# A change to a kernel

A Trainium2 kernel in raw Bass. Each change is traced through the code before it is run; then its result is given, and at the end why.

## The inputs

From the reference program:

~~~python
kernel_name = 'mk_gnn_ffn_d2_gnn_r32_ca5d2a'
~~~

The reference program's inputs, by name, type and shape:

~~~text
x: float32 [3125, 256]
src: int32 [50000]
dst: int32 [50000]
edge_weight: float32 [50000]
L0_gnn_weight: float32 [256, 256]
L0_ffn_router_w: float32 [8, 256]
L0_ffn_w1: float32 [8, 682, 256]
L0_ffn_w2: float32 [8, 256, 682]
L0_ffn_w3: float32 [8, 682, 256]
L1_gnn_W: float32 [256, 256]
L1_gnn_b: float32 [256]
L1_ffn_gamma: float32 [256]
L1_ffn_beta: float32 [256]
L1_ffn_Wr: float32 [256, 8]
L1_ffn_br: float32 [8]
L1_ffn_W1: float32 [8, 256, 512]
L1_ffn_b1: float32 [8, 512]
L1_ffn_W2: float32 [8, 512, 256]
L1_ffn_b2: float32 [8, 256]
~~~

## The kernel

This version passes the check below. Parts that the changes do not touch are left out, as marked.

~~~python
import concourse.bass as bass
from concourse import mybir
from contextlib import ExitStack
FP32 = mybir.dt.float32
FP16 = mybir.dt.float16
BF16 = mybir.dt.bfloat16
I32 = mybir.dt.int32
U16 = mybir.dt.uint16
ALU = mybir.AluOpType
ACT = mybir.ActivationFunctionType
AX = mybir.AxisListType
P = 128
NODES, C = 3125, 256
EDGES = 50000
NT = 26
FULL = NODES // P
REST = NODES - FULL * P
ROWS = NT * P
NB = FULL + 1
EC = 392
PADKEY = NT * P
CHUNKS = 392
PAIRS = CHUNKS + NB - 1
RANK_AT = 6
GU = 16
HT = PAIRS // GU
BEHIND = 3
RING = 36
GS = 8
XB = 98
W2_EARLY = 6
CP = 152
SLOTS = P * CHUNKS
MID = 1600
SU = 4
DU = 14
E8 = 8
H0 = 682
H0C = 6
H0R = H0 - 5 * P
H1 = 512
TT = 56
TP = 4
XS = [2, 4]
XC = C + 8
LAG = 5
LATE = 2
FT = NT // TP
TR = NT - FT * TP
DIRECT = 24
PRE = 56
GP = (EC - PRE) // TT
EPS = 1e-5
BIG = 3.0e38
HALF = H0 // 2
CLAMPED = "table() limits the offsets to those of the last tile or expert before they are stored"
class Chain:
    def __init__(self, eng, sem):
        self.eng, self.sem, self.n, self.i, self.per, self.start = eng, sem, 0, None, 0, 0
    def __call__(self, ins, wait=True):
        ins.then_inc(self.sem, 1)
        self.n += 1
        if wait:
            self.sync()
    def at(self):
        if self.i is None:
            return self.n
        return self.i * self.per + (self.start + self.n)
    def sync(self, lag=0):
        self.eng.wait_ge(self.sem, self.at() - lag)
    def loop(self, count, per, body, lo=0, at_block=False):
        if lo == 0:
            body(0)
            lo = 1
        entry = self.n
        with (whole_block if at_block else plain_loop)(self.eng, lo, count) as i:
            self.n, self.i, self.per, self.start = 0, i, per, entry - lo * per
            body(i)
            assert self.n == per, (self.n, per)
            self.i, self.n = None, entry + (count - lo) * per
def after(eng, sem, value):
    if isinstance(value, int) and value <= 0:
        return
    eng.wait_ge(sem, value)
def whole_block(eng, lo, count):
    return eng.bass.Fori(lo, count, engines=bass.OrderedEngineSet([eng.engine]), head_slot={eng.engine: 0})
def turns(eng, count, body, peel=1, at_block=False):
    for i in range(peel):
        body(i)
    with (whole_block if at_block else plain_loop)(eng, peel, count) as i:
        body(i)
def plain_loop(eng, lo, count):
    return eng.Fori(lo, count)
def gnn_moe_program(nc, x_in, src, dst, edge_weight, w_gnn0, router0, w13_0, w2_0,
                    w_gnn1, b_gnn1, gamma, beta, wr1, br1, w1_1, b1_1, w2_1, b2_1, out):
    ctx = ExitStack()
    with ctx:
        def sb(name, shape, dt=FP32):
            return ctx.enter_context(nc.sbuf_tensor(name, shape, dt))
        def sem(name):
            return ctx.enter_context(nc.semaphore(name))
        def dram(name, shape):
            return nc.dram_tensor(name, shape, FP32, kind="Internal").ap()
        support_t = dram("support_t", (ROWS, C))
        u1_t = dram("u1_t", (ROWS, C))
        u2_t = dram("u2_t", (ROWS, C))
        xn_t = [dram("xn0_t", (ROWS, C)), dram("xn1_t", (ROWS, XC))]
        y_t = dram("y_t", (TT * P, C))
        acc_t = dram("acc_t", (ROWS, C))
        sorted_t = [dram("sorted0_t", (SLOTS, 3)), dram("sorted1_t", (SLOTS + EC, 2))]
        tables = [support_t, u1_t, u2_t]
        X = sb("X", [P, NT * C])
        A = sb("A", [P, NT * C])
        W = sb("W", [P, 34112])
        S = sb("S", [P, 6 * C])
        iota_f = sb("iota_f", [P, P])
        ident = sb("ident", [P, P])
        below = sb("below", [P, P])
        ones = sb("ones", [P, P])
        iota_h = sb("iota_h", [P, PAIRS], FP16)
        pcol = sb("pcol", [P, 1])
        low_s = [sb("low0", [P, PAIRS]), sb("low1", [P, PAIRS])]
        idx_s = [sb("idx0", [P, CHUNKS], I32), sb("idx1", [P, CHUNKS], I32)]
        wgt_s = sb("wgt_s", [P, PAIRS])
        goff_sb = sb("goff_sb", [97, PAIRS + 4], U16)
        goff = [goff_sb[0:1, :], goff_sb[32:33, :]]
        ring_at = [goff_sb[64:65, 0:PAIRS], goff_sb[96:97, 0:PAIRS]]
        due_sb = sb("due_sb", [33, PAIRS], U16)
        due = [due_sb[0:1, :], due_sb[32:33, :]]
        bucket_of = sb("bucket_of", [P, PAIRS], FP16)
        chunk_of = sb("chunk_of", [P, PAIRS], FP16)
        consts = sb("consts", [P, 7])
        block_rows, tail, spare_row = consts[:, 0:4], consts[:, 4:6], consts[:, 6:7]
        dinv = sb("dinv", [P, NT])
        dinv2 = sb("dinv2", [P, NT])
        mv = sb("mv", [P, NT, 2])
        rstd = sb("rstd", [P, NT])
        stats = S[:, 0:NT // 2 * 6].rearrange("p (t n) -> p t n", n=6)
        small = sb("small", [P, 192])
        x3 = X[:, :].rearrange("p (t c) -> p t c", c=C)
        a3 = A[:, :].rearrange("p (t c) -> p t c", c=C)
        ps = ctx.enter_context(nc.psum_tensor("ps", [P, 8, 512], FP32))
        def slots(area, at):
            return area[:, at:at + TP * C].rearrange("p (s c) -> p s c", s=TP)
        ot = slots(S, 0)
        exp_out = slots(S, 0)
        def earr(k):
            return X[:, k * EC:(k + 1) * EC]
        key_f, val_f, oth_f, wh_f, wm_f, wl_f, lane_f, chunk_f, pos_f, t1_f, t2_f = [earr(k) for k in range(11)]
        key_i, oth_i, t1_i, t2_i = [earr(k).bitcast(I32) for k in range(11, 15)]
        w_f = earr(15)
        assert 16 * EC <= NT * C
        words0 = X[:, 11 * EC:11 * EC + 3 * CP].rearrange("p (t w) -> p t w", w=3)
        back0 = X[:, 0:3 * CHUNKS].rearrange("p (t w) -> p t w", w=3)
        behind0 = X[0:NB - 1, 6 * EC:6 * EC + PAIRS]
        HOP0 = E8 * 2 * 2 * H0
        kept = W[:, HOP0 + RING * C + 4 * P:HOP0 + RING * C + 4 * P + 4 * EC]
        words1 = kept[:, 0:2 * EC].rearrange("p (t w) -> p t w", w=2)
        place1 = kept[:, 2 * EC:3 * EC].bitcast(I32)
        key1 = kept[:, 3 * EC:4 * EC]
        ta1, tb1, pos1 = [S[:, k * EC:(k + 1) * EC] for k in range(3)]
        behind1 = S[0:NB - 1, 0:PAIRS]
        oc = A[:, 0:SU * CHUNKS // 2].bitcast(BF16).rearrange("p (s n) -> p s n", s=SU)
        LO = SU * CHUNKS // 2
        Lh = A[:, LO:LO + SU * 2 * 64].bitcast(FP16).rearrange("p (s k n) -> p s k n", s=SU, k=2)
        LB = LO + SU * 2 * 64
        Lb = A[:, LB:LB + SU * 4 * 64].bitcast(BF16).rearrange("p (s k n) -> p s k n", s=SU, k=4)
        low_oh = S[:, 0:DU * 64].bitcast(BF16).rearrange("p (s n) -> p s n", s=DU)
        tile_oh = S[:, DU * 64:DU * 64 + DU * NT // 2].bitcast(BF16).rearrange("p (s n) -> p s n", s=DU)
        ZW = CHUNKS // 4
        zero = A[:, NT * C - ZW:NT * C]
        W13N = 2 * 2 * H0
        W2N = H0C * C
        W13 = W[:, 0:E8 * W13N]
        W2 = W[:, E8 * W13N:E8 * (W13N + W2N)]
        wg0 = S[:, TP * C:TP * C + 2 * C].rearrange("p (k n) -> p k n", k=2)
        rwT = sb("rwT", [P, 2, E8])
        x0 = W[:, E8 * (W13N + W2N) - NT * C:E8 * (W13N + W2N)].rearrange("p (t c) -> p t c", c=C)
        assert NT * C <= E8 * W2N
        in_bucket = W13[:, 0:NB * EC].rearrange("p (b t) -> p b t", b=NB)
        runs = W13[:, NB * EC:2 * NB * EC].rearrange("p (b t) -> p b t", b=NB)
        o = 0
        def wslice(n):
            nonlocal o
            o += n
            return W[:, o - n:o]
        W1b = wslice(E8 * 2 * H1)
        W2b = wslice(E8 * 4 * C)
        b1b = wslice(E8 * H1)
        b2b = wslice(E8 * C)
        wgT = wslice(2 * C).rearrange("p (k n) -> p k n", k=2)
        bg = wslice(C)
        gamT = wslice(2)
        betT = wslice(2)
        wr_s = wslice(2 * E8).rearrange("p (k n) -> p k n", k=2)
        br_s = wslice(E8)
        HOP1 = o
        rows1 = wslice(RING * C)
        oh1 = wslice(4 * P)
        rows0 = W[:, HOP0:HOP0 + RING * C]
        oh0 = W[:, HOP0 + RING * C:HOP0 + RING * C + 4 * P]
        hop_base = (HOP0, HOP1, HOP1)
        hop_rows = [r.rearrange("p (g c) -> p g c", g=RING) for r in (rows0, rows1, rows1)]
        hop_oh = [r.rearrange("p (g c) -> p g c", g=4) for r in (oh0, oh1, oh1)]
        def spread_space(area, at):
            takes = area[:, at:at + 4 * PAIRS].rearrange("p (k j) -> p k j", k=4)
            turned = area[:, at + 4 * PAIRS:at + 4 * PAIRS + 8 * P].rearrange("p (n k l) -> p n k l", n=2, k=4)
            return takes, turned
        spread_in = [spread_space(X, 1664), spread_space(W, 0)]
        key_c = [X[:, 4352:4352 + CHUNKS], S[:, 512:512 + CHUNKS]]
        wgt_c = X[:, 4744:4744 + CHUNKS]
        PA = 3072 + 2 * H0
        passed = [A[:, k * C:(k + 1) * C] for k in range(NT // 2)]
        U1_PARTS = ((0, NT // 2), (NT // 2, FT * TP), (FT * TP, NT))
        def all_tiles(area, at):
            return area[:, at:at + NT * C].rearrange("p (t c) -> p t c", c=C)
        assert 2 * TP * C + NT * C <= RING * C
        xn = [slots(A, PA), all_tiles(rows0, 0), a3, all_tiles(rows1, RING * C - NT * C)]
        u1 = all_tiles(rows1, 0)
        xT = [slots(A, PA + TP * C), slots(A, TP * C), slots(rows1, TP * C), slots(A, TP * C)]
        inv_lane = [A[:, k * NB * 64:(k + 1) * NB * 64].bitcast(FP16).rearrange("p (t n) -> p t n", t=NB) for k in range(2)]
        INV = P
        inv_tile = [S[:, INV + k * NB * TT // 2:INV + (k + 1) * NB * TT // 2].bitcast(FP16).rearrange("p (t n) -> p t n", t=NB)
                    for k in range(2)]
        xs = [[A[:, k * C:(k + 1) * C] for k in range(2)], [X[:, k * XC:(k + 1) * XC] for k in range(4)]]
        fT = A[:, 512:512 + C]
        sil = A[:, 768:768 + H0]
        hh = A[:, 1450:1450 + H0]
        hT = A[:, 2132:2132 + H0C * P]
        ys = [A[:, 2900:2900 + 2 * C].rearrange("p (s c) -> p s c", s=2),
              X[:, 4 * XC:4 * XC + 4 * C].rearrange("p (s c) -> p s c", s=4)]
        yg = A[:, 0:2 * TP * C].rearrange("p (s k c) -> p s k c", s=TP, k=2)
        keptA = A[:, 3412:3412 + 4 * EC]
        words1A = keptA[:, 0:2 * EC].rearrange("p (t w) -> p t w", w=2)
        place1A = keptA[:, 2 * EC:3 * EC].bitcast(I32)
        key1A = keptA[:, 3 * EC:4 * EC]
        back1 = A[:, 5000:5000 + 2 * CHUNKS].rearrange("p (t w) -> p t w", w=2)
        R = 5100
        lg = A[:, R:R + NT * E8].rearrange("p (t e) -> p t e", e=E8)
        pr = A[:, R + 208:R + 416].rearrange("p (t e) -> p t e", e=E8)
        ta = A[:, R + 416:R + 624].rearrange("p (t e) -> p t e", e=E8)
        tb = A[:, R + 624:R + 832].rearrange("p (t e) -> p t e", e=E8)
        MS = A[:, R + 832:R + 832 + 2 * NT * E8].rearrange("p (e c) -> p e c", e=E8)
        v1 = A[:, R + 1248:R + 1248 + NT]
        v2 = A[:, R + 1274:R + 1274 + NT]
        v3 = A[:, R + 1300:R + 1300 + NT]
        fpos = A[:, R + 1326:R + 1326 + 2 * NT]
        ft1 = A[:, R + 1378:R + 1378 + 2 * NT]
        ft2 = A[:, R + 1430:R + 1430 + 2 * NT]
        run = A[:, TP * C:TP * C + 2 * NT * E8]
# ... lines 251 to 268 left out
        dve_step = sem("dve_step")
# ... lines 270 to 309 left out
        sort_ready = [sem(f"sort{k}_ready") for k in range(2)]
        proj = [{n: sem(f"proj{k}_{n}") for n in ("xn", "tr", "xt", "mm", "ev")} for k in range(4)]
        support_out = [sem(f"support_out{s}") for s in range(2)]
        routed = sem("routed")
# ... lines 314 to 328 left out
        NI = NT // 2
        def tile(ap3, t):
            if isinstance(t, int):
                return ap3[:, t, :]
            return ap3[:, bass.ds(t, 1), :].rearrange("p a c -> p (a c)")
        def col(ap2, t):
            return ap2[:, bass.ds(t, 1)] if not isinstance(t, int) else ap2[:, t:t + 1]
        def stores_of(h):
            return 16 * (FT + (1 if h < TR // 2 else 0))
        ON_DVE, ON_PE, ON_SP = (mybir.EngineType.DVE,), (mybir.EngineType.PE,), (mybir.EngineType.SP,)
        def in_registers(engine, row, lo, n, most):
            part = row[0:1, lo:lo + n] if isinstance(lo, int) else row[0:1, bass.ds(lo, n)]
            _, regs = nc.values_load_multi_w_load_instructions(part, engines=engine, min_val=0, max_val=most,
                                                              skip_runtime_bounds_check_because=CLAMPED)
            return regs
        def dues_in_registers(engine, row, lo):
            part = row[0:1, lo:lo + 8] if isinstance(lo, int) else row[0:1, bass.ds(lo, 8)]
            _, regs = nc.values_load_multi_w_load_instructions(part, engines=engine, min_val=1, max_val=CHUNKS)
            return regs
        def placed_in(columns, g):
            return sum(16 for c in range(columns) if c // 4 % 4 == g)
        @block.sync
        def _(sp):
            def load_x(to):
                for half in range(2):
                    part = slice(half * NI * C, (half + 1) * NI * C)
                    sp.dma_start(to[:, part], x_in[:, part]).then_inc(x_half_loaded[half], 16)
# ... lines 356 to 365 left out
            def store_tiles(table, from_slots, ready, done):
                rows = table.rearrange("(t p) c -> p t c", p=P)[:, :, 0:C]
                def turn(i, halves=2):
                    for h in range(halves):
                        q = TP * i + 2 * h
                        sp.wait_ge(ready, q + 2)
                        sp.nop(nofuse=True)
                        sp.dma_start(rows[:, q:q + 2, :] if isinstance(q, int) else rows[:, bass.ds(q, 2), :],
                                     from_slots[:, 2 * h:2 * h + 2, :]).then_inc(done[h], 16)
                turns(sp, FT, turn)
                turn(FT, TR // 2)
            store_tiles(support_t, ot, proj[0]["ev"], support_out)
            def store_halves(m, k):
                rows = xn_t[m].rearrange("(t p) c -> p t c", p=P)[:, :, 0:C]
                for h in range(2):
                    sp.wait_ge(proj[k]["xn"], NI * (h + 1))
                    sp.dma_start(rows[:, h * NI:(h + 1) * NI, :], xn[k][:, h * NI:(h + 1) * NI, :]).then_inc(xn_stored[m][h], 16)
            sp.wait_ge(ranked[0], 1)
# ... lines 384 to 394 left out
            def pairs(h, lo, hi):
                def turn(i):
                    come = dues_in_registers(ON_SP, due[min(h, 1)], 8 * i)
                    for g in range(8):
                        sp.wait_ge(arrived[h], come[g])
                        sp.sem_inc(pair_ready[h], 1)
                if hi - lo == 1:
                    turn(lo)
                else:
                    with sp.Fori(lo, hi) as i:
                        turn(i)
            sp.wait_ge(chunks_ready, 1)
            pairs(0, 0, 1)
            sp.wait_ge(hops_mm[0], 1)
            load_x(X)
            pairs(0, 1, PAIRS // 8)
            sp.wait_ge(hops_added[0], PAIRS)
            sp.wait_ge(ranked[1], 1)
            sp.wait_ge(relu_added, 2)
            sp.dma_start(keptA, kept).then_inc(kept_loaded, 16)
            store_halves(0, 1)
            yr = y_t.rearrange("(t p) c -> t p c", p=P)
            def store_y(q, s):
                sp.wait_ge(ffn[0]["ys"], q + 1)
                sp.nop(nofuse=True)
                row = yr[q, :, :] if isinstance(q, int) else yr[bass.ds(q, 1), :, :].rearrange("t p c -> (t p) c")
                sp.dma_start(row, ys[0][:, s, :]).then_inc(ys_stored[s], 16)
            with sp.Fori(0, TT // 2) as i:
                for s in range(2):
                    store_y(2 * i + s, s)
            for g in range(4):
                sp.wait_ge(placed[1][g], placed_in(EC, g))
            sp.dma_start(back1, sorted_t[1][0:SLOTS, :].rearrange("(p n) w -> p n w", p=P)).then_inc(placed_back[1], 16)
            sp.wait_ge(ffn[0]["y"], TT)
            sp.dma_start(wgT, w_gnn1.rearrange("p (k n) -> p k n", k=2)).then_inc(gnn1_loaded, 16)
            sp.dma_start(bg, b_gnn1.rearrange("(a n) -> a n", a=1).to_broadcast([P, C])).then_inc(gnn1_loaded, 16)
            for k in range(2):
                sp.dma_start(gamT[:, k:k + 1], gamma[k * P:(k + 1) * P].rearrange("(p a) -> p a", a=1)).then_inc(gnn1_loaded, 16)
                sp.dma_start(betT[:, k:k + 1], beta[k * P:(k + 1) * P].rearrange("(p a) -> p a", a=1)).then_inc(gnn1_loaded, 16)
            sp.dma_start(wr_s, wr1.rearrange("(k p) e -> p k e", p=P)).then_inc(gnn1_loaded, 16)
            sp.dma_start(br_s, br1.rearrange("(a n) -> a n", a=1).to_broadcast([P, E8])).then_inc(gnn1_loaded, 16)
            for h in (1, 2):
                rows = tables[h].rearrange("(t p) c -> p t c", p=P)
                if h == 1:
                    for n, (lo, hi) in enumerate(U1_PARTS):
                        sp.wait_ge(hop_start[1], n + 1)
                        sp.dma_start(rows[:, lo:hi, :], u1[:, lo:hi, :]).then_inc(hop_table[1], 16)
                else:
                    sp.wait_ge(hops_added[1], PAIRS)
                    for half in range(2):
                        sp.dma_start(rows[:, half * NI:(half + 1) * NI, :], a3[:, half * NI:(half + 1) * NI, :]).then_inc(hop_table[2], 16)
                if h == 1:
                    W1v = W1b.rearrange("p (e k n) -> p e k n", e=E8, k=2)
                    W2v = W2b.rearrange("p (e k n) -> p e k n", e=E8, k=4)
                    sp.wait_ge(chunks_ready, 2)
                    pairs(1, 0, 1)
                    sp.wait_ge(hops_mm[1], 1)
                    for e in range(E8):
                        pairs(1, 5 * e + 1, 5 * e + 6)
                        sp.dma_start(W1v[:, e], w1_1[e].rearrange("(k p) n -> p k n", p=P)).then_inc(ffn1_loaded, 16)
                        sp.dma_start(W2v[:, e], w2_1[e].rearrange("(k p) n -> p k n", p=P)).then_inc(ffn1_loaded, 16)
                    sp.dma_start(b1b, b1_1.rearrange("(a e) n -> a (e n)", a=1).to_broadcast([P, E8 * H1])).then_inc(ffn1_loaded, 16)
                    sp.dma_start(b2b, b2_1.rearrange("(a e) n -> a (e n)", a=1).to_broadcast([P, E8 * C])).then_inc(ffn1_loaded, 16)
                    pairs(1, 5 * E8 + 1, PAIRS // 8)
                else:
                    pairs(2, 0, PAIRS // 8)
            acc_rows = acc_t.rearrange("(t p) c -> p t c", p=P)
            for half in range(2):
                sp.wait_ge(residual_ready, half + 1)
                sp.dma_start(acc_rows[:, half * NI:(half + 1) * NI, :], x3[:, half * NI:(half + 1) * NI, :]).then_inc(residual_stored, 16)
            store_halves(1, 3)
            sp.wait_ge(gates_ready, 1)
            sp.dma_start(xn_t[1].rearrange("(t p) c -> p t c", p=P)[:, :, C:XC], tb).then_inc(gates_stored, 16)
            sp.wait_ge(y_scattered, 16 * TT)
            flat_out = out.rearrange("r c -> (r c)").rearrange("(a n) -> a n", a=P)
            flat_acc = acc_t[0:NODES, :].rearrange("r c -> (r c)").rearrange("(a n) -> a n", a=P)
            sp.dma_start(flat_out, flat_acc).then_inc(out_done, 16)
            sp.wait_ge(out_done, 16)
            sp.wait_ge(sorted_zeroed, 32)
            for s in range(2):
                sp.wait_ge(support_out[s], stores_of(s))
                sp.wait_ge(ys_stored[s], 16 * TT // 2)
                for m in range(2):
                    sp.wait_ge(xn_stored[m][s], 16)
            sp.wait_ge(hop_table[1], 16 * len(U1_PARTS))
            sp.wait_ge(hop_table[2], 32)
        @block.gpsimd
        def _(pool):
            pool.iota(iota_f[:, :], [[1, P]], base=0, channel_multiplier=0, allow_small_or_imprecise_dtypes=True).then_inc(pool_step, 1)
            pool.iota(iota_h[:, :], [[1, PAIRS]], base=0, channel_multiplier=0, allow_small_or_imprecise_dtypes=True).then_inc(pool_step, 1)
            pool.iota(pcol[:, :], [[0, 1]], base=0, channel_multiplier=1, allow_small_or_imprecise_dtypes=True).then_inc(pool_step, 1)
            def hop(h):
                rows, edges = hop_rows[h], idx_s[0 if h == 0 else 1]
                for c in range(CHUNKS):
                    if c % 2 == 0:
                        after(pool, arrived[h], c + 2 - GS)
                        after(pool, hops_mm[h], c + 1 - RING + NB)
                    pool.indirect_dma_start(rows[:, c % RING, :], None, tables[h],
                                            bass.IndirectOffsetOnAxis(ap=edges[:, c:c + 1], axis=0)
                                            ).then_inc(row_gathered[c % GS], 16)
            def place(k, places, words, lo, hi):
                for c in range(lo, hi):
                    if c % 4 == 0:
                        after(pool, placed[k][c // 4 % 4], 64 * (c // 16))
                    pool.indirect_dma_start(sorted_t[k], bass.IndirectOffsetOnAxis(ap=places[:, c:c + 1], axis=0),
                                            words[:, c, :], None).then_inc(placed[k][c // 4 % 4], 16)
            def mixture_rows(m):
                pool.wait_ge(token_ready, m + 1)
                for h in range(2):
                    pool.wait_ge(xn_stored[m][h], 16)
                def rows_of_tile(q):
                    pool.indirect_dma_start(xs[m][q % XS[m]], None, xn_t[m],
                                            bass.IndirectOffsetOnAxis(ap=token_of[:, q:q + 1], axis=0)
                                            ).then_inc(xs_loaded[m][q % XS[m]], 16)
                def scatter(q):
                    pool.wait_ge(ffn[1]["ys"], q + 1)
                    after(pool, y_scattered, 16 * q)
                    pool.indirect_dma_start(acc_t, bass.IndirectOffsetOnAxis(ap=token_of[:, q:q + 1], axis=0),
                                            ys[1][:, q % XS[1], :], None, compute_op=ALU.add).then_inc(y_scattered, 16)
                if m == 0:
                    for q in range(TT):
                        after(pool, ffn[0]["tx"], q - 1)
                        rows_of_tile(q)
                        place(1, place1A, words1A, PRE + GP * q, PRE + GP * (q + 1))
                else:
                    pool.wait_ge(gates_stored, 16)
                    pool.wait_ge(residual_stored, 32)
                    for q in range(TT + LAG):
                        if q < TT:
                            after(pool, ffn[1]["tx"], q + 1 - XS[1])
                            after(pool, ffn[1]["gate"], q + 1 - XS[1])
                            rows_of_tile(q)
                        if q >= LAG:
                            scatter(q - LAG)
            def gather_y():
                for s in range(2):
                    pool.wait_ge(ys_stored[s], 16 * TT // 2)
                for t in range(NT):
                    after(pool, comb_used, t + 1 - TP)
                    for k in range(2):
                        pool.indirect_dma_start(yg[:, t % TP, k, :], None, y_t,
                                                bass.IndirectOffsetOnAxis(ap=gath_i[:, k, t:t + 1], axis=0)
                                                ).then_inc(y_gathered[t % TP], 16)
            pool.wait_ge(sorted_zeroed, 32)
            pool.wait_ge(ranked[0], 1)
            place(0, t2_i, words0, 0, CP)
            for s in range(2):
                pool.wait_ge(support_out[s], stores_of(s))
            pool.wait_ge(sort_ready[0], 1)
            hop(0)
            pool.wait_ge(ranked[1], 1)
            place(1, place1, words1, 0, DIRECT)
            pool.wait_ge(kept_loaded, 16)
            place(1, place1A, words1A, DIRECT, PRE)
            mixture_rows(0)
            gather_y()
            pool.wait_ge(sort_ready[1], 1)
            pool.wait_ge(hop_table[1], 16 * len(U1_PARTS))
            hop(1)
            pool.wait_ge(hop_table[2], 32)
            hop(2)
            mixture_rows(1)
        @block.tensor
        def _(pe):
            def project(k, rhs, n):
                sm = proj[k]
                def product(q, s):
                    pe.wait_ge(sm["xt"], q + 1)
                    after(pe, sm["ev"], q - (TP - 1))
                    for b in range(2):
                        last = nc.tensor.matmul(ps[:, TP + s, 0:n], xT[k][:, s, b * P:(b + 1) * P], rhs[:, b, :],
                                                start=(b == 0), stop=(b == 1))
                    last.then_inc(sm["mm"], 1)
                def turn(i, tiles=TP):
                    for s in range(tiles):
                        q = TP * i + s
                        if k == 0:
                            pe.wait_ge(sm["xn"], q + 1)
                        after(pe, sm["xt"], q - (TP - 1))
                        for b in range(2):
                            last = nc.tensor.transpose(ps[:, s, b * P:(b + 1) * P], xn[k][:, s if k == 0 else q, b * P:(b + 1) * P], ident[:, :])
                        last.then_inc(sm["tr"], 1)
                    if not (isinstance(i, int) and i == 0):
                        for s in range(TP):
                            product(TP * (i - 1) + s, s)
                if k == 0:
                    turns(pe, FT, turn, peel=2)
                else:
                    pe.wait_ge(hops_added[2], PAIRS)
                    for i in range(FT):
                        turn(i)
                turn(FT, TR)
                for s in range(TR):
                    product(TP * FT + s, s)
            def route(k, rhs):
                sm = proj[k]
                def product(q):
                    pe.wait_ge(sm["xt"], q + 1)
                    for b in range(2):
                        last = nc.tensor.matmul(ps[:, TP, q * E8:(q + 1) * E8], xT[k][:, q % TP, b * P:(b + 1) * P], rhs[:, b, :],
                                                start=(b == 0), stop=(b == 1))
                    last.then_inc(sm["mm"], 1)
                for q in range(NT + LATE):
                    if q < NT:
                        pe.wait_ge(sm["xn"], q + 1)
                        after(pe, sm["xt"], q - (TP - 1))
                        for b in range(2):
                            last = nc.tensor.transpose(ps[:, q % TP, b * P:(b + 1) * P], xn[k][:, q, b * P:(b + 1) * P], ident[:, :])
                        last.then_inc(sm["tr"], 1)
                    if q >= LATE:
                        product(q - LATE)
            def prefix(k, n):
                pe.wait_ge(small_mm_in, k)
                nc.tensor.matmul(ps[:, 7, 0:n], below[:, :], cnt[:, 0:n], start=True, stop=True)
                nc.tensor.matmul(ps[:, 7, 32:32 + n], ones[:, :], cnt[:, 0:n], start=True, stop=True).then_inc(small_mm_out, 1)
            def buckets_behind(k, below_t):
                pe.wait_ge(small_mm_in, k)
                nc.tensor.matmul(ps[:, 7, 64:64 + PAIRS], ones[0:NB - 1, :], below_t, start=True, stop=True).then_inc(small_mm_out, 1)
            def spread(k):
                takes, turned = spread_in[k]
                parts = (key_c[0], wgt_c) if k == 0 else (key_c[1],)
                pe.wait_ge(chunks_ready, k + 1)
                for n, part in enumerate(parts):
                    for b in range(4):
                        last = nc.tensor.transpose(ps[0:XB, 5 + n, b * P:(b + 1) * P], part[:, b * XB:(b + 1) * XB], ident[:, :])
                    last.then_inc(turned_chunks, 1)
                pe.wait_ge(takes_ready, k + 1)
                for n in range(len(parts)):
                    pe.wait_ge(turned_copied, 2 * k + n + 1)
                    for b in range(4):
                        last = nc.tensor.matmul(ps[:, (4, 7)[n], 0:PAIRS], turned[0:XB, n, b, :], takes[0:XB, b, :],
                                                start=(b == 0), stop=(b == 3))
                    last.then_inc(spread_mm, 1)
            def invert(m):
                for k in range(2):
                    pe.wait_ge(token_onehots, 2 * m + k + 1)
                    for t in range(NB):
                        last = nc.tensor.matmul(ps[:, 6, 0:TT], inv_lane[k][:, t, :], inv_tile[k][:, t, :],
                                                start=(k == 0 and t == 0), stop=(k == 1 and t == NB - 1), skip_group_check=True)
                    last.then_inc(token_mm, 1)
            pe.wait_ge(const_ready, 3)
            prefix(1, NB)
            buckets_behind(2, behind0)
            pe.wait_ge(wg0_loaded, 32)
            pe.wait_ge(ends_taken, 1)
            project(0, wg0, C)
            pe.wait_ge(proj[0]["ev"], NT)
            def sort_columns(i):
                for s in range(SU):
                    q = SU * i + s
                    pe.wait_ge(sort_onehot, q + 1)
                    pe.wait_ge(sort_weighted, q + 1)
                    start = isinstance(i, int) and s == 0
                    for j in range(5):
                        piece = Lh[:, s, j, :] if j < 2 else Lb[:, s, j - 1, :]
                        last = nc.tensor.matmul(ps[:, j, 0:CHUNKS], piece, oc[:, s, :],
                                                start=start, stop=not start, skip_group_check=True)
                    last.then_inc(sort_mm, 1)
            def hop(h):
                k, oh = min(h, 1), hop_oh[h]
                def turn(i):
                    for g in range(GU):
                        q = GU * i + g
                        if g % 16 == 0:
                            at = in_registers(ON_PE, ring_at[k], q, 16, (RING - 1) * C)
                        pe.wait_ge(pair_ready[h], q + 1)
                        pe.wait_ge(hops_oh[h], q + 1)
                        after(pe, hops_added[h], q - 3)
                        nc.tensor.matmul(ps[:, g % 4, 0:C], oh[:, g % 4, :], W[:, bass.ds(at[g % 16] + hop_base[h], C)],
                                         start=True, stop=True).then_inc(hops_mm[h], 1)
                if h == 0:
                    turns(pe, RANK_AT, turn)
                    prefix(3, NB)
                    turn(RANK_AT)
                    buckets_behind(4, behind1)
                    with pe.Fori(RANK_AT + 1, HT) as i:
                        turn(i)
                else:
                    turns(pe, HT, turn)
            def mixture(m):
                sm = ffn[m]
                nj = H0C if m == 0 else 4
                def rows_of(j):
                    return H0R if (m == 0 and j == 5) else P
                def turn_x(q, s, i):
                    pe.wait_ge(xs_loaded[m][s], i * 16 + 16)
                    for b in range(2):
                        last = nc.tensor.transpose(ps[:, 6, b * P:(b + 1) * P], xs[m][s][:, b * P:(b + 1) * P], ident[:, :])
                    last.then_inc(sm["tx"], 1)
                def turn_h(q):
                    pe.wait_ge(sm["hh"], q + 1)
                    for j in range(nj):
                        n = rows_of(j)
                        last = nc.tensor.transpose(ps[0:n, 4 + j // 4, (j % 4) * P:(j % 4 + 1) * P], hh[:, j * P:j * P + n], ident[:, :])
                    last.then_inc(sm["th"], 1)
                def up(q, e):
                    pe.wait_ge(sm["fT"], q + 1)
                    if m == 0:
                        for part in range(4):
                            for b in range(2):
                                at = b * 2 * H0 + part * HALF
                                last = nc.tensor.matmul(ps[:, part, 0:HALF], fT[:, b * P:(b + 1) * P],
                                                        W13[:, bass.ds(e * W13N + at, HALF)], start=(b == 0), stop=(b == 1))
                        last.then_inc(sm["h"], 1)
                    else:
                        for b in range(2):
                            last = nc.tensor.matmul(ps[:, 0, :], fT[:, b * P:(b + 1) * P],
                                                    W1b[:, bass.ds(e * (2 * H1) + b * H1, H1)], start=(b == 0), stop=(b == 1))
                        last.then_inc(sm["h"], 1)
                def down(q, e, count=None):
                    pe.wait_ge(sm["hT"], q + 1)
                    after(pe, sm["ys"], q)
                    w, n_w = (W2, W2N) if m == 0 else (W2b, 4 * C)
                    if count is not None:
                        pe.wait_ge(counted_onehot, count + 1)
                        for j in range(DU):
                            nc.tensor.matmul(ps[:, 7, C:C + NT], low_oh[:, j, :], tile_oh[:, j, :],
                                             start=(j == 0), stop=(j == DU - 1))
                    for j in range(nj):
                        n = rows_of(j)
                        last = nc.tensor.matmul(ps[:, 7, 0:C], hT[0:n, j * P:(j + 1) * P],
                                                w[0:n, bass.ds(e * n_w + j * C, C)], start=(j == 0), stop=(j == nj - 1))
                    last.then_inc(sm["y"], 1)
                def expert(q):
                    return in_registers(ON_PE, eoff, q, 1, E8 - 1)[0]
                def turn(i, last=False):
                    for s in range(XS[m]):
                        q = XS[m] * i + s
                        first = isinstance(i, int) and i == 0 and s == 0
                        if not first:
                            turn_h(q - 1)
                        up(q, expert(q))
                        if not (last and s == XS[m] - 1):
                            turn_x(q + 1, (s + 1) % XS[m], i + (s + 1) // XS[m])
                        if not first:
                            down(q - 1, expert(q - 1), i - 1 if m == 0 and s == 0 else None)
                turn_x(0, 0, 0)
                turns(pe, TT // XS[m] - 1, turn)
                turn(TT // XS[m] - 1, last=True)
                turn_h(TT - 1)
                down(TT - 1, expert(TT - 1), TT // 2 - 1 if m == 0 else None)
            turns(pe, (EC - CP) // SU, sort_columns)
            spread(0)
            hop(0)
            route(1, rwT)
            prefix(5, E8)
            invert(0)
            pe.wait_ge(routed, 1)
            pe.wait_ge(weights_loaded, 2 * 16 * E8)
            mixture(0)
            spread(1)
            hop(1)
            hop(2)
            pe.wait_ge(gnn1_loaded, 16 * 8)
            project(2, wgT, C)
            route(3, wr_s)
            prefix(6, E8)
            invert(1)
            pe.wait_ge(routed, 2)
            pe.wait_ge(ffn1_loaded, 16 * (2 * E8 + 2))
            mixture(1)
        @block.scalar
        def _(act):
            AF = nc.scalar.activation
            def evacuation(q, s, n):
                act.wait_ge(proj[0]["mm"], q + 1)
                after(act, support_out[s // 2], n * 16)
                AF(ot[:, s, :], ps[:, TP + s, 0:C], ACT.Copy).then_inc(proj[0]["ev"], 1)
            def exps(q, s, n):
                act.wait_ge(proj[2]["ev"], q + 1)
                after(act, act_step, q - (TP - 1))
                AF(exp_out[:, s, :], tile(a3, q), ACT.Exp, bias=col(rstd, q), accum_out=col(dinv2, q)).then_inc(act_step, 1)
            def project(k, evacuate=None):
                late = 2
                sm = proj[k]
                def turn(i, tiles=TP):
                    for s in range(tiles):
                        q = TP * i + s
                        act.wait_ge(sm["tr"], q + 1)
                        after(act, sm["mm"], q - (TP - 1))
                        AF(xT[k][:, s, :], ps[:, s, 0:C], ACT.Copy).then_inc(sm["xt"], 1)
                    if evacuate and not (isinstance(i, int) and i < late):
                        for s in range(TP):
                            evacuate(TP * (i - late) + s, s, i - late)
                turns(act, FT, turn, peel=3)
                turn(FT, TR)
                if evacuate:
                    for i in range(FT + 1 - late, FT + 1):
                        for s in range(TP if i < FT else TR):
                            evacuate(TP * i + s, s, i)
            def route(k, second_root):
                sm = proj[k]
                for q in range(NT):
                    if q == NI - 1:
                        root(second_root, NI, NT)
                    act.wait_ge(sm["tr"], q + 1)
                    after(act, sm["mm"], q - (TP - 1))
                    if k == 3:
                        scale_shift(xT[k][:, q % TP, :], ps[:, q % TP, 0:C]).then_inc(sm["xt"], 1)
                    else:
                        AF(xT[k][:, q % TP, :], ps[:, q % TP, 0:C], ACT.Copy).then_inc(sm["xt"], 1)
            def scale_shift(out_ap, in_ap):
                for b in range(2):
                    last = AF(out_ap[:, b * P:(b + 1) * P], in_ap[:, b * P:(b + 1) * P], ACT.Identity,
                              scale=gamT[:, b:b + 1], bias=betT[:, b:b + 1])
                return last
            def root(k, lo, hi):
                part = rstd[:, lo:hi]
                act.wait_ge(dve_to_act, k)
                AF(part, part, ACT.Sqrt).then_inc(act_to_dve, 1)
# ... lines 805 to 816 left out
            def support():
                sm = proj[0]
                for step in range(NT + 8):
                    if step < NT:
# ... lines 821 to 837 left out
            def weigh(i):
                for s in range(SU):
                    q = SU * i + s
                    act.wait_ge(sort_onehot_plain, q + 1)
                    after(act, sort_mm, q - SU + 1)
                    for j, part in enumerate((wh_f, wm_f, wl_f)):
                        last = AF(Lb[:, s, 1 + j, :], Lb[:, s, 0, :], ACT.Copy, scale=col(part, q + CP))
                    last.then_inc(sort_weighted, 1)
            turns(act, (EC - CP) // SU, weigh)
            def copy_turned(k):
                for n in range(2 - k):
                    act.wait_ge(turned_chunks, 2 * k + n + 1)
                    AF(spread_in[k][1][0:XB, n, :, :].rearrange("p k l -> p (k l)"), ps[0:XB, 5 + n, :], ACT.Copy).then_inc(turned_copied, 1)
            def report(h):
                def turn(i):
                    for g in range(GS):
                        act.wait_ge(row_gathered[g], i * 16 + (16 * (CHUNKS // GS) * h + 16))
                        act.sem_inc(arrived[h], 1)
                turns(act, CHUNKS // GS, turn)
            def mixture(m):
                sm = ffn[m]
                def transposed_x(q):
                    act.wait_ge(sm["tx"], q + 1)
                    if m == 1:
                        scale_shift(fT, ps[:, 6, 0:C]).then_inc(sm["fT"], 1)
                    else:
                        AF(fT, ps[:, 6, 0:C], ACT.Copy).then_inc(sm["fT"], 1)
                def transposed_h(q):
                    act.wait_ge(sm["th"], q + 1)
                    if m == 0:
                        AF(hT[:, 0:512], ps[:, 4, :], ACT.Copy)
                        AF(hT[:, 512:640], ps[:, 5, 0:P], ACT.Copy)
                        AF(hT[0:H0R, 640:768], ps[0:H0R, 5, P:2 * P], ACT.Copy).then_inc(sm["hT"], 1)
                    else:
                        AF(hT[:, 0:512], ps[:, 4, :], ACT.Copy).then_inc(sm["hT"], 1)
                def nonlinear(q):
                    if m == 0:
                        act.wait_ge(sm["h"], q + 1)
                        for part in range(2):
                            AF(sil[:, part * HALF:(part + 1) * HALF], ps[:, part, 0:HALF], ACT.Silu).then_inc(sm["act"], 1)
                    else:
                        act.wait_ge(sm["bias"], q + 1)
                        AF(hh[:, 0:H1], sil[:, 0:H1], ACT.Gelu).then_inc(sm["hh"], 1)
# ... lines 881 to 892 left out
                turns(act, TT // 2 - 1, turn)
                turn(TT // 2 - 1, last=True)
                transposed_h(TT - 1)
            def load_w2(e):
                act.dma_start(W2[:, e * W2N:(e + 1) * W2N], w2_0[:, e * W2N:(e + 1) * W2N]).then_inc(weights_loaded, 16)
# ... lines 898 to 930 left out
        def _(dve):
            V = nc.vector
            ch = Chain(dve, dve_step)
            loop = ch.loop
            MID_TURN = -(-NI // TP)
            def tile_stats(lo, hi, xv=x3):
                for t in range(lo, hi):
                    ch(V.bn_stats(stats[:, t - lo, :], xv[:, t, :]), wait=False)
                ch.sync()
                for t in range(lo, hi):
                    ch(V.bn_aggr(mv[:, t, :], stats[:, t - lo, :]), wait=False)
                ch.sync()
            def half_stats(half, xv=x3):
                tile_stats(NI * half, NI * (half + 1), xv)
            def part_root(lo, hi):
                V.tensor_scalar(rstd[:, lo:hi], mv[:, lo:hi, 1], EPS, None, ALU.add).then_inc(dve_to_act, 1)
            def half_root(half):
                part_root(half * NI, (half + 1) * NI)
            def half_normalised(half, root_number, k):
                part = slice(half * NI, (half + 1) * NI)
                dve.wait_ge(act_to_dve, root_number)
                ch(V.reciprocal(rstd[:, part], rstd[:, part]))
                for t in range(half * NI, (half + 1) * NI):
                    normalise(t, xn[k][:, t, :], rstd).then_inc(proj[k]["xn"], 1)
            def normalise(t, out_ap, scale, xv=x3):
                return V.tensor_scalar(out_ap, tile(xv, t), mv_mean(t), col(scale, t), ALU.subtract, ALU.mult)
            def mv_mean(t):
                return mv[:, bass.ds(t, 1), 0:1].rearrange("p a b -> p (a b)") if not isinstance(t, int) else mv[:, t, 0:1]
            ch(V.memset(small[:, :], 0.0))
            ch(V.memset(small[:, 186:187], EPS), wait=False)
            ch(V.memset(zero, 0.0))
            V.memset(ones[:, :], 1.0).then_inc(const_ready, 1)
            dve.wait_ge(pool_step, 3)
            V.tensor_scalar(ident[:, :], iota_f[:, :], pcol[:, :], None, ALU.is_equal).then_inc(const_ready, 1)
            V.tensor_scalar(below[:, :], iota_f[:, :], pcol[:, :], None, ALU.is_gt).then_inc(const_ready, 1)
            for b in range(4):
                ch(V.tensor_scalar(block_rows[:, b:b + 1], pcol[:, :], float(XB * b), None, ALU.add), wait=False)
# ... lines 968 to 980 left out
            def offsets_begin(below_t):
                ch(V.tensor_copy(i1[:, 0:NB], incl[:, 0:NB]))
                ch(V.tensor_scalar(i2[:, 0:NB], i1[:, 0:NB], 7, None, ALU.arith_shift_right))
                ch(V.tensor_tensor(padn[:, 0:NB], i2[:, 0:NB], iota_f[:, 0:NB], ALU.add))
                ch(V.tensor_tensor(padn[0:NB, 0:NB], padn[0:NB, 0:NB], ident[0:NB, 0:NB], ALU.mult))
                ch(V.tensor_reduce(small[0:NB, 188:189], padn[0:NB, 0:NB], AX.X, ALU.add))
                V.tensor_scalar(below_t, iota_h[0:NB - 1, :], -1.0, small[0:NB - 1, 188:189], ALU.add, ALU.is_ge).then_inc(small_mm_in, 1)
            def table(starts, count, n, width, ends):
                ch(V.memset(count, 0.0))
                for b in range(n):
                    ch(V.scalar_tensor_tensor(count, starts, incl[0:1, b:b + 1], count, ALU.is_ge, ALU.add))
                ch(V.tensor_scalar(count, count, float(ends), float(width), ALU.min, ALU.mult))
            def split_key(key, low_out, tile_out, tile_i, shift=None):
                ch(V.tensor_scalar(tile_i, key, 7, None, ALU.arith_shift_right), wait=False)
                ch(V.tensor_copy(low_out, key) if shift is None else V.tensor_scalar(low_out, key, shift, None, ALU.add))
                ch(V.tensor_copy(tile_out, tile_i))
            def running(b, key, bucket, first, oh_t, scan_t, pos):
                ch(V.tensor_scalar(oh_t, key, bucket, None, ALU.is_equal))
                ch(V.tensor_tensor_scan(scan_t, oh_t, oh_t, first, ALU.add, ALU.max))
                ch(V.tensor_tensor(scan_t, oh_t, scan_t, ALU.mult))
                ch(V.tensor_tensor(pos, pos, scan_t, ALU.add))
            def buckets_taken(k):
                V.tensor_copy(bucket_of[:, :], ps[:, 7, 64:64 + PAIRS]).then_inc(ends_taken, 1)
                dve.wait_ge(ends_taken, k + 1)
                ch(V.scalar_tensor_tensor(chunk_of[:, :], bucket_of[:, :], -1.0, iota_h[:, :], ALU.mult, ALU.add))
# ... lines 1006 to 1017 left out
            def takes(k):
                for b in range(4):
                    ch(V.tensor_scalar(spread_in[k][0][:, b, :], chunk_of[:, :], block_rows[:, b:b + 1], None, ALU.is_equal), wait=(b == 3))
                dve.sem_inc(takes_ready, 1)
            def lows(k):
                dve.wait_ge(spread_mm, 2 * k + 1)
                ch(V.scalar_tensor_tensor(low_s[k][:, :], bucket_of[:, :], -float(P), ps[:, 4, 0:PAIRS], ALU.mult, ALU.add))
                if k == 0:
                    dve.wait_ge(spread_mm, 2)
                    ch(V.tensor_copy(wgt_s[:, :], ps[:, 7, 0:PAIRS]))
# ... lines 1028 to 1030 left out
            def count_along(b):
                ch(V.tensor_tensor_scan(runs[:, b, :], in_bucket[:, b, :], in_bucket[:, b, :], 0.0, ALU.add, ALU.max), wait=False)
# ... lines 1033 to 1096 left out
            def hop(h):
                e = 0 if h == 0 else 1
                oh = hop_oh[h]
                def onehot(q, g):
                    after(dve, hops_mm[h], q - 3)
                    if h == 0:
                        ins = V.tensor_scalar(oh[:, g % 4, :], iota_f[:, :], col(low_s[e], q), col(wgt_s, q), ALU.is_equal, ALU.mult)
                    else:
                        ins = V.tensor_scalar(oh[:, g % 4, :], iota_f[:, :], col(low_s[e], q), None, ALU.is_equal)
                    ins.then_inc(hops_oh[h], 1)
# ... lines 1107 to 1116 left out
                def offsets_of(n):
                    return in_registers(ON_DVE, goff[e], n, GU, (NB - 1) * (C if e == 0 else 1))
# ... lines 1119 to 1128 left out
                if h == 0:
                    turn(0, {9: second_words})
                    loop(RANK_AT, 5, lambda i: turn(i, {3 * n: second_count(n) for n in range(5)}), lo=1, at_block=True)
                    turn(RANK_AT, {0: second_counted, 8: second_ends})
                    loop(RANK_AT + 14, 8, lambda i: turn(i, {2: second_rank(0), 10: second_rank(1)}), lo=RANK_AT + 1,
                         at_block=True)
                    turn(RANK_AT + 14, {2: second_places, 6: second_offsets})
                    with whole_block(dve, RANK_AT + 15, HT) as i:
                        turn(i)
                else:
                    turns(dve, HT, turn, at_block=True)
                offs = in_registers(ON_DVE, goff[e], PAIRS, BEHIND, (NB - 1) * (C if e == 0 else 1))
                for n in range(BEHIND):
                    add(PAIRS - BEHIND + n, (PAIRS - BEHIND + n) % GU, offs[n])
                dve.wait_ge(hops_added[h], PAIRS)
            def second_words(i):
                dve.wait_ge(edges_loaded[1], 32)
                ch(V.tensor_copy(words1[:, :, 1], ta1.bitcast(I32)), wait=False)
                split_key(place1, words1[:, :, 0], key1, pos1.bitcast(I32))
            def second_count(n):
                def count(i):
                    b = 5 * i - 5 + n
                    ch(V.tensor_scalar(tb1, key1, iota_f[:, bass.ds(b, 1)], None, ALU.is_equal, ALU.add,
                                       accum_out=cnt[:, bass.ds(b, 1)]))
                return count
            def second_counted(i):
                V.memset(pos1, 0.0).then_inc(small_mm_in, 1)
            def second_ends(i):
                dve.wait_ge(small_mm_out, 3)
                padded_ends(NB, 0)
                offsets_begin(behind1)
            def second_rank(n):
                def rank(i):
                    dve.wait_ge(small_mm_out, 4)
                    b = 2 * i - 2 * (RANK_AT + 1) + n
                    running(b, key1, iota_f[:, bass.ds(b, 1)], init[:, bass.ds(b, 1)], ta1, tb1, pos1)
                return rank
# ... lines 1166 to 1174 left out
            def second_offsets(i):
                buckets_taken(1)
                pair_tables(1, 32)
            hop(0)
            def relu_half(half):
                dve.wait_ge(x_half_loaded[half], 32)
                part = slice(half * NI * C, (half + 1) * NI * C)
                V.scalar_tensor_tensor(X[:, part], A[:, part], 0.0, X[:, part], ALU.max, ALU.add).then_inc(relu_added, 1)
                dve.wait_ge(relu_added, half + 1)
            def routed_logits(k):
                dve.wait_ge(proj[k]["mm"], NT)
                got = ps[:, TP, 0:NT * E8].rearrange("p (t e) -> p t e", e=E8)
                if k == 1:
                    ch(V.tensor_copy(lg, got))
                else:
                    ch(V.tensor_tensor(lg, got, br_s.rearrange("p (a e) -> p a e", a=1).to_broadcast([P, NT, E8]), ALU.add))
            def bc(v):
                return v.rearrange("p (t a) -> p t a", a=1).to_broadcast([P, NT, E8])
# ... lines 1193 to 1237 left out
                    def spread(cols, n):
                        return cols.rearrange("p (t a) -> p t a", a=1).to_broadcast([P, NB, n])
# ... lines 1240 to 1301 left out
                def count(i, half):
                    for j in range(half * DU // 2, (half + 1) * DU // 2):
                        c = bass.ds(i * DU + j, 1)
                        V.tensor_scalar(low_oh[:, j, :], iota_f[:, :], low1A[:, c], None, ALU.is_equal)
                        ins = V.tensor_scalar(tile_oh[:, j, :], iota_f[:, 0:NT], key1A[:, c], None, ALU.is_equal)
                    if half:
                        ins.then_inc(counted_onehot, 1)
# ... lines 1309 to 1339 left out
                def turn(i, tiles=TP):
                    for s in range(tiles):
                        t = TP * i + s
                        dve.wait_ge(y_gathered[s], i * 32 + 32)
                        ch(V.scalar_tensor_tensor(tile(x3, t), yg[:, s, 0, :], col(gate[:, 0, :], t), tile(x3, t), ALU.mult, ALU.add))
                        V.scalar_tensor_tensor(tile(x3, t), yg[:, s, 1, :], col(gate[:, 1, :], t), tile(x3, t), ALU.mult, ALU.add).then_inc(comb_used, 1)
                def messages(n, lo, hi):
                    dve.wait_ge(act_to_dve, 5 + n)
                    ch(V.reciprocal(rstd[:, lo:hi], rstd[:, lo:hi]))
                    ch(V.tensor_tensor(cnt[:, lo:hi], rstd[:, lo:hi], dinv[:, lo:hi], ALU.mult))
                    for t in range(lo, hi):
                        ins = normalise(t, u1[:, t, :], cnt)
                    ins.then_inc(hop_start[1], 1)
# ... lines 1353 to 1390 left out
            def take_logits(t, s):
                dve.wait_ge(proj[2]["mm"], t + 1)
                ch(V.tensor_tensor(tile(a3, t), ps[:, TP + s, 0:C], bg, ALU.add))
                V.tensor_reduce(col(rstd, t), tile(a3, t), AX.X, ALU.max, negate=True).then_inc(proj[2]["ev"], 1)
            dve.wait_ge(gnn1_loaded, 16 * 8)
            for t in range(NT):
                take_logits(t, t % TP)
            dve.wait_ge(proj[2]["ev"], NT)
            dve.wait_ge(log_sum_ready, 1)
            ch(V.tensor_tensor(cnt, rstd[:, :], dinv2[:, :], ALU.subtract))
            def residual_half(half):
                for t in range(half * NI, (half + 1) * NI):
                    ch(V.scalar_tensor_tensor(tile(x3, t), tile(a3, t), col(cnt, t), tile(x3, t), ALU.add, ALU.add), wait=False)
                ch.sync()
                dve.sem_inc(residual_ready, 1)
# ... lines 1406 to 1422 left out
_OUT = ((3125, 256), 'float32')
def kernel(**inputs):
# ... lines 1425 to 1429 left out
    def by_partition(a):
        blocks = a.reshape(a.shape[0] // P, P, a.shape[1])
        return blocks.transpose(1, 0, 2).reshape(P, -1)
    def edges(name, rest):
        a = given[name]
        return _np.concatenate([a, _np.full(P * EC - EDGES, rest, a.dtype)]).reshape(P, EC)
# ... lines 1436 to 1456 left out
    for name, a in laid.items():
        a = _np.ascontiguousarray(a)
        arrays[f"in_{name}_dram"] = a
        args[name] = nc.dram_tensor(f"in_{name}_dram", a.shape, _mybir.dt.from_np(a.dtype), kind="ExternalInput").ap()
    out = nc.dram_tensor("out_dram", _OUT[0], _mybir.dt.from_np(_np.dtype(_OUT[1])), kind="ExternalOutput").ap()
# ... lines 1462 to 1469 left out
~~~

## The check

Each version is built for the chip and then run in the instruction-level simulator with its race detector on. The run must end, and the outputs must be finite and agree with the reference within bounds. A version can fail by a data race, a semaphore race, a deadlock, NaN or inf, wrong values, a read of memory that it has not written, or a refusal by the build. The simulator fills memory that was never written with NaN and refuses most reads of bytes that still belong to an earlier tile.

## Change 1, to the kernel above

~~~diff
--- before.py
+++ after.py
@@ -47,6 +47,7 @@
 LATE = 2
 FT = NT // TP
 TR = NT - FT * TP
+FILL = {1: 56, 3: 68}
 DIRECT = 24
 PRE = 56
 GP = (EC - PRE) // TT
@@ -594,6 +595,10 @@
                         last = nc.tensor.matmul(ps[:, TP, q * E8:(q + 1) * E8], xT[k][:, q % TP, b * P:(b + 1) * P], rhs[:, b, :],
                                                 start=(b == 0), stop=(b == 1))
                     last.then_inc(sm["mm"], 1)
+                if k == 3:
+                    pe.wait_ge(proj[2]["ev"], NT)
+                for n in range(FILL[k]):
+                    nc.tensor.matmul(ps[:, 6, 0:P], below[:, :], ones[:, :], start=True, stop=True)
                 for q in range(NT + LATE):
                     if q < NT:
                         pe.wait_ge(sm["xn"], q + 1)
~~~

### Trace

1. The diff, in order.
   - Hunk 1 adds a Python dict `FILL = {1: 56, 3: 68}`. It touches no buffer.
   - Hunk 2 sits in the PE's `route(k, rhs)`, before the `for q in range(NT + LATE)` loop. For `k == 3` it adds `pe.wait_ge(proj[2]["ev"], NT)`. For both routes it adds `FILL[k]` matmuls into `ps[:, 6, 0:P]`, reading `below` and `ones`, with `start=True, stop=True` and no increment.

2. Keys and trips. The printed PE stream calls `route(1, rwT)` and `route(3, wr_s)` only, so both lookups succeed: 56 trips, then 68. The loop is plain Python and unrolled, so no loop register or chain count changes.

3. Operand legality. `below` and `ones` are both [128,128] FP32 in SBUF. The output is 128 partitions by 128 fp32, 512 bytes at the start of the 2 KiB bank 6. `prefix` already uses `below[:, :]` as stationary operand, and `ones` has the same dtype as moving operand. The contraction spans 128 partitions on both sides.

4. Are the operands written first? The DVE runs `V.memset(ones[:, :], 1.0).then_inc(const_ready, 1)`, then the `ident` and `below` writes with one increment each. The PE passed `pe.wait_ge(const_ready, 3)` before `prefix(1, NB)`. Both tensors are separate `sb` allocations, not views of X, A, W or S, and the later `prefix(5, E8)` and `prefix(6, E8)` still use them as constants.

5. Could bank 6 still be read by another engine when `route(1)` begins? Its earlier writers are:
   - `project(0)`, whose products go to banks 4..7; `pe.wait_ge(proj[0]["ev"], NT)` covers the ACT evacuations.
   - `spread(0)`, where n=1 transposes into `ps[0:XB, 5 + n, ...]`, bank 6. ACT reads it in `copy_turned(0)` and increments `turned_copied`. The PE waits for `2 * k + n + 1`, that is 2 at n=1, before its second product.

   `hop(0)` then writes banks 0..3 and the two inner products use bank 7. So ACT's last printed read of bank 6 precedes the first filler.

6. Does anything read elsewhere while the 56 fillers run? The last `add` turns concern the hop outputs in banks 0..3. Those are different banks, so a `PSUM_COLLISION` does not arise. The body of `add` is left out, but hop outputs lie only in `g % 4`.

7. The `route(3)` site is tighter. `project(2)` writes `ps[:, TP + s, 0:n]`; s=2 is bank 6, at q=2, 6, ..., 22. DVE reads them in `take_logits(t, t % TP)`. Without a wait, the fillers could meet the read of t=22, since the tail only checks `after(pe, sm["ev"], q - 3)`: q=25 asks for 22, while t=22 completes at ev=23. The added wait asks for NT=26. Each `ev` increment is on the `tensor_reduce`, which follows a `ch(...)` that waits for the PSUM-reading add. Therefore ev=26 implies that all 26 reads have finished.

8. Can that wait hang? The increments need `proj[2]["mm"]` up to 26. The PE issues all 24 full-tile products and the two of the tail inside `project(2)`, ahead of the wait. DVE's other prerequisite, `gnn1_loaded` at 128, is one that the PE has itself already passed. Nothing in `take_logits` depends on `route(3)`. The only printed producer on `proj[2]["ev"]` is this loop, so 26 is reached exactly.

9. Older ACT reads of bank 6 from `mixture(0)`: `transposed_x` increments `fT`, and `up(q, ...)` waits `q + 1`, through q=55. They closed before `spread(1)`, which uses bank 5 alone.

10. What happens to bank 6 afterwards? `route` uses banks 0..3 and 4, and `prefix` uses bank 7. `invert(m)` starts its group in bank 6 with `start=(k == 0 and t == 0)`, which clears the bits and overwrites columns 0:56. Could filler values leak into the sums? The Trainium skill's PSUM page says a `first_mm` write clears the whole bank's bits and overwrites, so the ones-product is discarded. The read covers the TT columns that `invert` writes.

11. Same-engine overlap: 56 or 68 writes to identical bytes, then `invert`'s, all without semaphores. The Trainium skill's TensorE page states that MATMULs start and complete in program order, and every one here uses a full 128-row contraction, so separate row tiles are not involved. No accumulation group is open in bank 6 at either site: `spread(0)` only transposed there, and `project(2)` closed its groups with `stop`.

12. Weighing. The riskiest new access is the filler write into bank 6 at `route(3)`, against DVE's read of `project(2)` products; `pe.wait_ge(proj[2]["ev"], NT)` closes it. The `route(1)` site rests on the `turned_copied` wait. Remaining doubt lies in left-out readers of bank 6. The forecast is a pass, with results unchanged.

Verdict before the run: it passes the check (chance of passing: 94 in 100).

### Result

The version passed the check. It also gave the right result on a Trainium2 chip.

## Why change 1 passed

A near version failed with a data race:

~~~text
PsumBankConflict: PSUM bank conflict (core 0): PE WRITE(ps) and the earlier DVE READ(ps) both use PSUM bank 6, partitions 0-31, and nothing orders them: the earlier instruction is DVE instruction #5156 and engine PE is only synchronized with DVE instructions through #5155.
Prior Instruction I-18837 : DVE TensorTensor wait:S[proj2_mm]>=23 out=[dt.float32@A_set+5632:[[6656, 128], [1, 256]]] in=[dt.float32@ps_set+3072:[[4096, 128], [1, 256]], dt.float32@W_set+23040:[[34112, 128], [1, 256]]] op=AluOpType.add  update:S[dve_step]++1
[cut]
~~~

From that version to this one:

~~~diff
--- before.py
+++ after.py
@@ -596,4 +596,6 @@
                                                 start=(b == 0), stop=(b == 1))
                     last.then_inc(sm["mm"], 1)
+                if k == 3:
+                    pe.wait_ge(proj[2]["ev"], NT)
                 for n in range(FILL[k]):
                     nc.tensor.matmul(ps[:, 6, 0:P], below[:, :], ones[:, :], start=True, stop=True)
~~~

The easiest place to break is the start of `route(3, wr_s)`. `project(2)` puts its products in `ps[:, TP + s, 0:n]`, so s=2 lands in bank 6 for q=2, 6, ..., 22. DVE reads them in `take_logits` with `V.tensor_tensor(tile(a3, t), ps[:, TP + s, 0:C], bg, ALU.add)`. The fillers write `ps[:, 6, 0:P]` and come before the first `sm["xn"]` wait.

The near version lacks `pe.wait_ge(proj[2]["ev"], NT)`. There the last ordering is the product of q=25, with `after(pe, sm["ev"], q - (TP - 1))`: ev ≥ 22, which covers t=0 to 21. The message names the next DVE instruction, an add waiting for `proj2_mm` ≥ 23, which is t=22. Its operands agree: `ps_set+3072` is 6 × 512, and `A_set+5632` is 22 × 256. PE was synchronized only through #5155 and the read is #5156. The part of the message shown does not print the PE instruction; by the printed code it is a filler, since the fillers are the only PE writes to bank 6 between the product of q=22 and `invert(1)`.

With the wait, ev = 26 means every add has finished, because each `ev` increment sits on a `tensor_reduce` behind a `ch(...)` wait. The rule comes from the message and from the Trainium skill's PSUM page: two engines on one bank and quadrant must be ordered.

At `route(1)`, `turned_copied` ≥ 2 orders ACT's bank 6 read. Later `invert` overwrites with `start`.

The trace in hindsight. Step 7 decided it, down to the exact read: t=22, with the PE ordered only through ev = 22, as the near version's message confirms. Step 9 has one false phrase: spread(1) "uses bank 5 alone". For k=1 it transposes into bank 5 and also multiplies into `ps[:, (4, 7)[n], 0:PAIRS]` with n=0, which is bank 4. Bank 6 is still untouched, so the conclusion stands. Step 6 rested partly on the left-out body of `add`, and step 12 left open unseen readers of bank 6; the pass settles that doubt for the simulator, and the chip run gave the right result.

To carry over. When filler matmuls are added into a PSUM bank, find the last read of that bank by another engine and check which count the PE has really waited for: a ring wait such as `q - (TP - 1)` leaves the last few reads uncovered.
